# Folding the per-batch residual gates into the output and feed-forward weights, with per-batch weight reloads, GpSimd scaling and rewired semaphores

A Trainium2 kernel in raw Bass, reviewed for correctness before it was run.

## The reference

~~~python
import numpy as np
import jax
import jax.numpy as jnp
def _softmax(x, axis=-1):
    return jax.nn.softmax(x, axis=axis)
def _gelu(x):
    return jax.nn.gelu(x, approximate=True)
def _silu(x):
    return jax.nn.silu(x)
def _sigmoid(x):
    return jax.nn.sigmoid(x)
def _layernorm(x, axis=-1, eps=1e-05):
    m = jnp.mean(x, axis=axis, keepdims=True)
    v = jnp.var(x, axis=axis, keepdims=True)
    return (x - m) / jnp.sqrt(v + eps)
def _scatter_add(tgt, idx, src, axis=0):
    return tgt.at[idx].add(src)
def _segment_sum(src, seg, n):
    return jax.ops.segment_sum(src, seg, n)
kernel_name = 'mk_adaln_d1_jaxref_r2_ec4483'
def setup_inputs(seed: int=0):
    np.random.seed(seed)
    _w = jnp.asarray
    def _L0_attn_setup():
        import jax, jax.numpy as jnp
        import numpy as np
        B, S, DIN, DOUT, H, KVH = (2, 1024, 512, 512, 16, 16)
        HD = DOUT // H
        CB = 16
        CS = 16
        SB = 8
        TOPK = 2
        WIN = 128
        SCALE = 1.0 / np.sqrt(HD)
        def _rope(x, hd):
            b, s, d = x.shape
            xh = x.reshape(b, s, d // hd, hd)
            half = hd // 2
            inv = 1.0 / 10000.0 ** (jnp.arange(half, dtype=jnp.float32) * 2.0 / hd)
            ang = jnp.arange(s, dtype=jnp.float32)[:, None] * inv[None, :]
            cos = jnp.cos(ang)[None, :, None, :]
            sin = jnp.sin(ang)[None, :, None, :]
            x1, x2 = (xh[..., 0::2], xh[..., 1::2])
            out = jnp.stack([x1 * cos - x2 * sin, x1 * sin + x2 * cos], axis=-1)
            return out.reshape(b, s, d)
        def _masked_softmax(scores, mask):
            s = jnp.where(mask, scores, -jnp.inf)
            m = jnp.max(s, axis=-1, keepdims=True)
            m = jnp.where(jnp.isfinite(m), m, jnp.zeros_like(m))
            e = jnp.exp(s - m)
            den = jnp.sum(e, axis=-1, keepdims=True)
            return jnp.where(den > 0, e / jnp.where(den > 0, den, 1.0), jnp.zeros_like(e))
        key = jax.random.key(seed)
        ks = jax.random.split(key, 12)
        sc_in = 1.0 / np.sqrt(DIN)
        sc_out = 1.0 / np.sqrt(DOUT)
        return {'x': jax.random.normal(ks[0], (B, S, DIN), jnp.float32), 'Wq': jax.random.normal(ks[1], (DIN, DOUT), jnp.float32) * sc_in, 'Wk': jax.random.normal(ks[2], (DIN, KVH * HD), jnp.float32) * sc_in, 'Wv': jax.random.normal(ks[3], (DIN, KVH * HD), jnp.float32) * sc_in, 'Wo': jax.random.normal(ks[4], (DOUT, DOUT), jnp.float32) * sc_out, 'bo': jnp.zeros((DOUT,), jnp.float32), 'wk_comp': jax.random.normal(ks[5], (CB,), jnp.float32), 'wv_comp': jax.random.normal(ks[6], (CB,), jnp.float32), 'pe': jax.random.normal(ks[7], (CB, KVH * HD), jnp.float32), 'Wg': jax.random.normal(ks[8], (DIN, 3), jnp.float32) * sc_in, 'bg': jnp.zeros((3,), jnp.float32)}
    _L0_attn_in = _L0_attn_setup()
    def _L0_ffn_setup():
        import jax, jax.numpy as jnp
        import numpy as np
        B, S, D = (8, 2048, 512)
        E, R, K = (6, 16, 2)
        key = jax.random.key(seed)
        ks = jax.random.split(key, 9)
        sc = 0.02
        return {'x': jax.random.normal(ks[0], (B, S, D), jnp.float32), 'base_W': jax.random.normal(ks[1], (D, D), jnp.float32) * sc, 'base_b': jax.random.normal(ks[2], (D,), jnp.float32) * sc, 'shared_A': jax.random.normal(ks[3], (R, D), jnp.float32) * sc, 'shared_B': jax.random.normal(ks[4], (D, R), jnp.float32) * sc, 'routed_A': jax.random.normal(ks[5], (E, R, D), jnp.float32) * sc, 'routed_B': jax.random.normal(ks[6], (E, D, R), jnp.float32) * sc, 'router_W': jax.random.normal(ks[7], (E, D), jnp.float32) * sc, 'router_b': jax.random.normal(ks[8], (E,), jnp.float32) * sc}
    _L0_ffn_in = _L0_ffn_setup()
    _L0_c = _w((lambda *s: np.random.randn(*s).astype(np.float32) * 0.05)(8, 512))
    _L0_wmod = _w((lambda *s: np.random.randn(*s).astype(np.float32) * 0.05)(512, 6 * 512) * 512 ** (-0.5))
    _d = {'L0_attn_x': _L0_attn_in['x'], 'L0_attn_Wq': _L0_attn_in['Wq'], 'L0_attn_Wk': _L0_attn_in['Wk'], 'L0_attn_Wv': _L0_attn_in['Wv'], 'L0_attn_Wo': _L0_attn_in['Wo'], 'L0_attn_bo': _L0_attn_in['bo'], 'L0_attn_wk_comp': _L0_attn_in['wk_comp'], 'L0_attn_wv_comp': _L0_attn_in['wv_comp'], 'L0_attn_pe': _L0_attn_in['pe'], 'L0_attn_Wg': _L0_attn_in['Wg'], 'L0_attn_bg': _L0_attn_in['bg'], 'L0_ffn_base_W': _L0_ffn_in['base_W'], 'L0_ffn_base_b': _L0_ffn_in['base_b'], 'L0_ffn_shared_A': _L0_ffn_in['shared_A'], 'L0_ffn_shared_B': _L0_ffn_in['shared_B'], 'L0_ffn_routed_A': _L0_ffn_in['routed_A'], 'L0_ffn_routed_B': _L0_ffn_in['routed_B'], 'L0_ffn_router_W': _L0_ffn_in['router_W'], 'L0_ffn_router_b': _L0_ffn_in['router_b'], 'L0_c': _L0_c, 'L0_wmod': _L0_wmod}
    _x0 = _d['L0_attn_x']
    _d['L0_attn_x'] = jax.random.normal(jax.random.fold_in(jax.random.key(seed), 1), (8, 1024, 512), dtype=_x0.dtype)
    del _x0
    return _d
def reference(L0_attn_x, L0_attn_Wq, L0_attn_Wk, L0_attn_Wv, L0_attn_Wo, L0_attn_bo, L0_attn_wk_comp, L0_attn_wv_comp, L0_attn_pe, L0_attn_Wg, L0_attn_bg, L0_ffn_base_W, L0_ffn_base_b, L0_ffn_shared_A, L0_ffn_shared_B, L0_ffn_routed_A, L0_ffn_routed_B, L0_ffn_router_W, L0_ffn_router_b, L0_c, L0_wmod):
    def _L0_attn_ref(x, Wq, Wk, Wv, Wo, bo, wk_comp, wv_comp, pe, Wg, bg):
        import jax, jax.numpy as jnp
        import numpy as np
        B, S, DIN, DOUT, H, KVH = (2, 1024, 512, 512, 16, 16)
        HD = DOUT // H
        CB = 16
        CS = 16
        SB = 8
        TOPK = 2
        WIN = 128
        SCALE = 1.0 / np.sqrt(HD)
        def _rope(x, hd):
            b, s, d = x.shape
            xh = x.reshape(b, s, d // hd, hd)
            half = hd // 2
            inv = 1.0 / 10000.0 ** (jnp.arange(half, dtype=jnp.float32) * 2.0 / hd)
            ang = jnp.arange(s, dtype=jnp.float32)[:, None] * inv[None, :]
            cos = jnp.cos(ang)[None, :, None, :]
            sin = jnp.sin(ang)[None, :, None, :]
            x1, x2 = (xh[..., 0::2], xh[..., 1::2])
            out = jnp.stack([x1 * cos - x2 * sin, x1 * sin + x2 * cos], axis=-1)
            return out.reshape(b, s, d)
        def _masked_softmax(scores, mask):
            s = jnp.where(mask, scores, -jnp.inf)
            m = jnp.max(s, axis=-1, keepdims=True)
            m = jnp.where(jnp.isfinite(m), m, jnp.zeros_like(m))
            e = jnp.exp(s - m)
            den = jnp.sum(e, axis=-1, keepdims=True)
            return jnp.where(den > 0, e / jnp.where(den > 0, den, 1.0), jnp.zeros_like(e))
        b, s, _ = x.shape
        q = _rope(x @ Wq, HD)
        k = _rope(x @ Wk, HD)
        v = x @ Wv
        nb = (s - CB) // CS + 1
        kb = k[:, :nb * CS].reshape(b, nb, CB, -1) + pe[None, None]
        vb = v[:, :nb * CS].reshape(b, nb, CB, -1) + pe[None, None]
        ck = jnp.einsum('bnkd,k->bnd', kb, wk_comp)
        cv = jnp.einsum('bnkd,k->bnd', vb, wv_comp)
        q4 = q.reshape(b, s, H, HD).transpose(0, 2, 1, 3)
        k4 = k.reshape(b, s, KVH, HD).transpose(0, 2, 1, 3)
        v4 = v.reshape(b, s, KVH, HD).transpose(0, 2, 1, 3)
        ck4 = ck.reshape(b, nb, KVH, HD).transpose(0, 2, 1, 3)
        cv4 = cv.reshape(b, nb, KVH, HD).transpose(0, 2, 1, 3)
        sc = jnp.einsum('bhsd,bhnd->bhsn', q4, ck4) * SCALE
        comp_mask = (jnp.arange(nb) + 1) * CS <= jnp.arange(s)[:, None]
        a_comp = _masked_softmax(sc, comp_mask[None, None])
        out_comp = jnp.einsum('bhsn,bhnd->bhsd', a_comp, cv4).transpose(0, 2, 1, 3).reshape(b, s, DOUT)
        imp = sc.mean(axis=(1, 2))
        _, top_idx = jax.lax.top_k(imp, TOPK)
        pos = (top_idx * CS)[:, :, None] + jnp.arange(SB)[None, None, :]
        pos = pos.reshape(b, TOPK * SB)
        valid = pos < s
        posc = jnp.minimum(pos, s - 1)
        sel_k = jnp.take_along_axis(k, posc[..., None], axis=1) * valid[..., None]
        sel_v = jnp.take_along_axis(v, posc[..., None], axis=1) * valid[..., None]
        M = TOPK * SB
        ks4 = sel_k.reshape(b, M, KVH, HD).transpose(0, 2, 1, 3)
        vs4 = sel_v.reshape(b, M, KVH, HD).transpose(0, 2, 1, 3)
        ss = jnp.einsum('bhsd,bhmd->bhsm', q4, ks4) * SCALE
        causal_sel = jnp.arange(s)[None, :, None] >= pos[:, None, :]
        a_sel = _masked_softmax(ss, (causal_sel & valid[:, None, :])[:, None])
        out_sel = jnp.einsum('bhsm,bhmd->bhsd', a_sel, vs4).transpose(0, 2, 1, 3).reshape(b, s, DOUT)
        sw = jnp.einsum('bhsd,bhtd->bhst', q4, k4) * SCALE
        rows = jnp.arange(s)[:, None]
        cols = jnp.arange(s)[None, :]
        wmask = (cols <= rows) & (cols > rows - WIN)
        a_win = _masked_softmax(sw, wmask[None, None])
        out_win = jnp.einsum('bhst,bhtd->bhsd', a_win, v4).transpose(0, 2, 1, 3).reshape(b, s, DOUT)
        g = jax.nn.softmax(x @ Wg + bg, axis=-1)
        out = g[..., 0:1] * out_comp + g[..., 1:2] * out_sel + g[..., 2:3] * out_win
        return out @ Wo + bo
    def _L0_ffn_ref(x, base_W, base_b, shared_A, shared_B, routed_A, routed_B, router_W, router_b):
        import jax, jax.numpy as jnp
        import numpy as np
        B, S, D = (8, 2048, 512)
        E, R, K = (6, 16, 2)
        base_out = jax.lax.stop_gradient(jnp.einsum('bsi,oi->bso', x, base_W) + base_b)
        shared_out = jnp.einsum('bsr,or->bso', jnp.einsum('bsi,ri->bsr', x, shared_A), shared_B)
        logits = jnp.einsum('bsi,ei->bse', x, router_W) + router_b
        gate = jax.nn.softmax(logits, axis=-1)
        topk_w, topk_i = jax.lax.top_k(gate, K)
        sparse_w = jnp.sum(jax.nn.one_hot(topk_i, E, dtype=gate.dtype) * topk_w[..., None], axis=-2)
        sparse_w = sparse_w / (jnp.sum(sparse_w, axis=-1, keepdims=True) + 1e-06)
        h = jnp.einsum('bsi,eri->bser', x, routed_A)
        routed_outs = jnp.einsum('bser,eor->bseo', h, routed_B)
        routed_out = jnp.einsum('bseo,bse->bso', routed_outs, sparse_w)
        return base_out + shared_out + routed_out
    x = L0_attn_x
    mod = (_silu(L0_c) @ L0_wmod).reshape(L0_c.shape[0], 6, 1, -1)
    sa, ca, ga, sb, cb, gb = (mod[:, 0], mod[:, 1], mod[:, 2], mod[:, 3], mod[:, 4], mod[:, 5])
    ga = (2 * (ga >= 0) - 1) * jnp.maximum(jnp.abs(ga), 0.25)
    gb = (2 * (gb >= 0) - 1) * jnp.maximum(jnp.abs(gb), 0.25)
    h = _layernorm(x, axis=-1) * (1 + ca) + sa
    x = x + ga * _L0_attn_ref(h, L0_attn_Wq, L0_attn_Wk, L0_attn_Wv, L0_attn_Wo, L0_attn_bo, L0_attn_wk_comp, L0_attn_wv_comp, L0_attn_pe, L0_attn_Wg, L0_attn_bg)
    h = _layernorm(x, axis=-1) * (1 + cb) + sb
    x = x + gb * _L0_ffn_ref(h, L0_ffn_base_W, L0_ffn_base_b, L0_ffn_shared_A, L0_ffn_shared_B, L0_ffn_routed_A, L0_ffn_routed_B, L0_ffn_router_W, L0_ffn_router_b)
    return x
_drawn_inputs = setup_inputs
def setup_inputs(seed=0):
    import zlib
    import numpy as np
    out = dict(_drawn_inputs(seed))
    spreads = {'L0_attn_bo': (0.0, 0.376), 'L0_attn_bg': (0.0, 0.8)}
    factors = {'L0_ffn_base_b': 8.0,
     'L0_ffn_shared_A': 6.975,
     'L0_ffn_shared_B': 7.027,
     'L0_ffn_routed_A': 8.0,
     'L0_ffn_routed_B': 8.0,
     'L0_ffn_router_W': 8.0,
     'L0_ffn_router_b': 8.0}
    for name, (base, spread) in spreads.items():
        noise = np.random.default_rng([zlib.crc32(name.encode()), seed]).standard_normal(out[name].shape)
        drawn = base * np.exp(spread * noise) if base else spread * noise
        out[name] = jnp.asarray(drawn.astype(out[name].dtype))
    for name, factor in factors.items():
        out[name] = (out[name] * factor).astype(out[name].dtype)
    return out
~~~

## The kernel before

This version passed the check below.

Parts that the change does not touch are left out, as marked.

~~~python
from contextlib import ExitStack
import numpy as np
import concourse.bass as bass
from concourse import mybir
F32 = mybir.dt.float32
F32R = mybir.dt.float32r
BF16 = mybir.dt.bfloat16
U32 = mybir.dt.uint32
ALU = mybir.AluOpType
ACT = mybir.ActivationFunctionType
AX = mybir.AxisListType
P = 128
B, S, D = 8, 1024, 512
NT = S // P
NC = D // P
H, HD = 16, 32
CB, NB = 16, 64
SB, TOPK = 8, 2
NSEL = SB * TOPK
CS = NSEL + NB
E, R = 6, 16
NZ = R + E * R
SCALE = 1.0 / np.sqrt(HD)
NEG = -1e30
FLOOR = -1e29
EPS = 1e-5
C_ID, C_ROT, C_BLK, C_TOK, C_IO, C_WM, C_CM, C_END = np.cumsum(
# ... lines 28 to 47 left out
N_FIRST = 3 + P // CB + 7
C_UNITS = 4
SILU_STEPS = 3
GUARD_STEPS = 3 + 3 + 5 + 8 + 1
SETUP_V = GUARD_STEPS + 1
SETUP_G = 7
CS_STEPS = 9
G_STEPS = 3
B_STEPS = 5 + 8 * TOPK
R_STEPS = 16
SLOT_ORDER = [("HT", 1), ("Y", 0), ("Q", 1), ("H2T", 0), ("K", 1), ("Z", 0), ("G", 1), ("QT", 0), ("F", 1), ("KT", 0),
              ("ZT", 0), ("V", 0)]
TURN_ORDER = [("HT", 1), ("Y", 0), ("Q", 1), ("V", 0), ("K", 1), ("H2T", 0), ("QT", 1), ("KT", 0), ("G", 1), ("Z", 0),
# ... lines 61 to 65 left out
SETUP_UNITS = [(f"MOD{i}", 0, i % 2) for i in range(6)] + [("MODT", 0, 0)]
HEAD_UNITS = [("HT", 0, 2)] + [(u, t + (u == "HT"), bank) for t in range(NT - 1)
                               for u, bank in (("Q", 0), ("K", 1), ("G", 3), ("HT", 2), ("V", 0), ("QT", 1), ("KT", 2))]
TURN_UNITS = [u for u in segment_units(c2=False, a=True) if u[1] == NT - 1 and u[0] != "HT"]
SEGMENTS = {"pro": SETUP_UNITS + HEAD_UNITS + TURN_UNITS, "loop": segment_units(c2=True, a=True),
# ... lines 71 to 94 left out
WN_STEPS = 20
ZT_ROUND = 5
def tp_rounds(t):
    return len(tile_blocks(t)) // 4
TP_BATCH = sum(tp_rounds(t) for t in range(NT))
def tp_before(b, t):
    return TP_BATCH * b + sum(tp_rounds(u) for u in range(t))
def program(nc, x, wqkv, wo, wbt, wa, wb, cT, wmod, bo, bg, rb, wcomp, pe, pet, wg, const, gscr, out):
    with ExitStack() as ctx:
        def sb(name, shape, dt=F32):
            return ctx.enter_context(nc.sbuf_tensor(name, shape, dt))
        def sem(name):
            return ctx.enter_context(nc.semaphore(name))
# ... lines 108 to 199 left out
        ps_s = [ctx.enter_context(nc.psum_tensor(f"ps_s{i}", [P, 512], F32)) for i in range(3)]
        ps_m = [ctx.enter_context(nc.psum_tensor(f"ps_m{i}", [P, 512], F32)) for i in range(2)]
        ps_m += ps_s[1:]
        ps_t = ctx.enter_context(nc.psum_tensor("ps_t", [P, 4, P], F32))
        ps_o = ctx.enter_context(nc.psum_tensor("ps_o", [P, NC, P], F32))
        t_banks = [ps_t] + [ps_s[i][:].rearrange("p (k n) -> p k n", k=4) for i in range(2)]
        ps_c = ctx.enter_context(nc.psum_tensor("ps_c", [P, D], F32))
        d_first = sem("d_first")
        d_w = sem("d_w")
        d_mod = [sem("d_mod0"), sem("d_mod1")]
        d_xa = [sem("d_xa0"), sem("d_xa1")]
        d_xc = [sem("d_xc0"), sem("d_xc1")]
        d_scr = sem("d_scr")
        d_gbc = sem("d_gbc")
        d_out = sem("d_out")
        d_wqkv = sem("d_wqkv")
        started = sem("started")
        set_v, set_a, set_g = sem("set_v"), sem("set_a"), sem("set_g")
        m_full = [sem(f"m_full{i}") for i in range(4)]
# ... lines 219 to 232 left out
        rope_ok = sem("rope_ok")
        qsum_ok = sem("qsum_ok")
        g_ok, g_exp = sem("g_ok"), sem("g_exp")
        c_full, c_done = sem("c_full"), sem("c_done")
        ckp_ok = sem("ckp_ok")
        ckr_ok = sem("ckr_ok")
        ck_spread = sem("ck_spread")
        b_ok = sem("b_ok")
        xb_ok = sem("xb_ok")
        y_ok = sem("y_ok")
        r_ok, r_exp = sem("r_ok"), sem("r_exp")
        o_ok = sem("o_ok")
        modc_ok, moda_ok = sem("modc_ok"), sem("moda_ok")
        whi_ok, wlo_ok = sem("whi_ok"), sem("wlo_ok")
        hhi_ok, hlo_ok = sem("hhi_ok"), sem("hlo_ok")
        credited = (set_v, set_a, set_g, *m_full, *m_done, *s_full, *s_done, t_full, t_done, pv_done, o_done,
                    wmax_ok, wn_ok, cs_ok, cs_exp, cs_shift, cs_norm, lna, lnc, lnap, lncp, rope_ok, qsum_ok, g_ok, g_exp,
                    c_full, c_done, ckp_ok, ckr_ok, ck_spread, b_ok, xb_ok, y_ok, r_ok, r_exp, o_ok, modc_ok, moda_ok,
                    whi_ok, wlo_ok, hhi_ok, hlo_ok)
        def m_bank(seg, b, name, t):
            bank, _ = m_unit(seg, b, name, t)
            return ps_m[bank], m_done[bank]
        def m_free_at(seg, b, name, t):
            bank, before = m_unit(seg, b, name, t)
            return m_done[bank], before + 1
        def m_full_at(seg, b, name, t):
            bank, before = m_unit(seg, b, name, t)
            return m_full[bank], before + 2
        def m_done_at(seg, b, name, t):
            bank, before = m_unit(seg, b, name, t)
            return m_done[bank], before + 2
# ... lines 264 to 266 left out
        def _(sp):
# ... lines 268 to 270 left out
            sp.sem_inc(d_out, 16)
            sp.dma_start(cT_s[:], cT.rearrange("(c p) b -> p c b", p=P)).then_inc(d_first, 16)
            sp.dma_start(cst[:], const[:, 0:C_WM]).then_inc(d_first, 16)
            sp.dma_start(masks, const[:, C_WM:C_END]).then_inc(d_first, 16)
            n_first = 3
            def load_mod(i):
                if i >= 2:
                    bank, before = m_unit("pro", 0, f"MOD{i - 2}", 0)
                    sp.wait_ge(m_full[bank], before + 2)
                sp.dma_start(wm_ring[:, i % 2], wmod[:, i * D:(i + 1) * D].rearrange("(c p) n -> p c n", p=P)
                             ).then_inc(d_mod[i % 2], 16)
            load_mod(0)
            load_mod(1)
            for i in range(P // CB):
                sp.dma_start(wcol[i * CB:(i + 1) * CB, :], wcomp[1].rearrange("(p a) -> p a", a=1)).then_inc(d_first, 16)
                n_first += 1
            for dst, src in ((pe_s[:], pe), (bo_s, bo.partition_broadcast(B)), (bg_s[:], bg.partition_broadcast(P)),
# ... lines 288 to 290 left out
                             (peT[:], pet.rearrange("(c p) k -> p c k", p=P))):
                sp.dma_start(dst, src).then_inc(d_first, 16)
                n_first += 1
            assert n_first == N_FIRST
            def load_xa(T_former, b, t):
                if T_former is not None:
                    sp.wait_ge(rope_ok, 2 * T_former + 2)
                sp.dma_start(xa[:, t % 2, :], x[b, t * P:(t + 1) * P, :]).then_inc(d_xa[t % 2], 16)
            def load_xc(T, b, t):
                if t > 1:
                    sp.wait_ge(r_ok, R_STEPS * (T - 2) + 2)
                sp.dma_start(xc[:, t % 2, :], x[b, t * P:(t + 1) * P, :]).then_inc(d_xc[t % 2], 16)
            def load_gates(b):
                sp.wait_ge(o_ok, NT * b + 1)
                sp.wait_ge(d_scr, 16 * 3)
                for i in range(3):
                    sp.dma_start(gbc[:, i, :], gscr[i, b, :].partition_broadcast(P)).then_inc(d_gbc, 16)
            load_xa(None, 0, 0)
            load_xa(None, 0, 1)
            for i in range(3):
                sp.dma_start(w_stage[i], wqkv[:, i * D:(i + 1) * D].rearrange("(c p) n -> p c n", p=P)).then_inc(d_wqkv, 16)
            for i in range(2, 6):
                load_mod(i)
            sp.dma_start(wo_s[:], wo.rearrange("(c p) n -> p c n", p=P)).then_inc(d_w, 16)
            sp.dma_start(wbt_s[:], wbt.rearrange("(c p) n -> p c n", p=P)).then_inc(d_w, 16)
            sp.dma_start(wa_s[:], wa.rearrange("(c p) n -> p c n", p=P)).then_inc(d_w, 16)
            sp.dma_start(wb_s[:], wb).then_inc(d_w, 16)
            sp.wait_ge(set_v, GUARD_STEPS + 1)
            for i in range(3):
                sp.dma_start(gscr[i], gr[:, i, :]).then_inc(d_scr, 16)
            for t in range(2, NT):
                load_xa(t - 2, 0, t)
            load_xa(NT - 2, 1, 0)
            def batch(b, a):
                load_gates(b)
                load_xc(NT * b, b, 0)
                for s in range(1, NT + 1):
                    if s < NT:
                        load_xc(NT * b + s, b, s)
                    if a and s < NT:
                        load_xa(NT * b + NT + s - 2, b + 1, s)
                if a:
                    load_xa(NT * (b + 1) + NT - 2, (b + 2) % B, 0)
            with sp.Fori(0, B - 1) as b:
                batch(b, True)
            batch(B - 1, False)
            sp.wait_ge(d_out, 16 * (B * NT + 1))
            sp.wait_ge(d_scr, 48)
        @block.tensor
        def _(pe_):
            def m_target(seg, b, name, t):
                bank, _ = m_unit(seg, b, name, t)
                return ps_m[bank], m_full[bank]
# ... lines 344 to 352 left out
            pe_.wait_ge(*m_free_at("pro", 0, "MODT", 0))
            ps, full = m_target("pro", 0, "MODT", 0)
            pe_.wait_ge(*m_done_at("pro", 0, "MOD4", 0))
            pe_.wait_ge(*m_done_at("pro", 0, "MOD5", 0))
            for i in range(4):
                for c in range(NC):
                    k = (i * NC + c) * B
                    mm = pe_.transpose(ps[:, k:k + B], modr[:, i, c * P:(c + 1) * P], ident[0:B, 0:B])
            mm.then_inc(full, 1)
            pe_.wait_ge(d_w, 16 * 4)
            pe_.wait_ge(whi_ok, 4)
            pe_.wait_ge(wlo_ok, 4)
            pe_.wait_ge(set_v, SETUP_V + 1)
            def transpose_h(seg, b, t, T):
                pe_.wait_ge(*m_free_at(seg, b, "HT", t))
                ps, full = m_target(seg, b, "HT", t)
                pe_.wait_ge(lna, 4 * T + 5)
                for c in range(NC):
                    mm = pe_.transpose(ps[:, c * P:(c + 1) * P], xa[:, t % 2, c * P:(c + 1) * P], ident)
# ... lines 372 to 401 left out
            def compress(seg, b, t, T, batch_a):
                dst = ps_c[NB:P, :]
                if t == 0:
                    pe_.wait_ge(c_done, C_UNITS * batch_a + 1)
                    pe_.matmul(dst, pew[:, :], pe_s[:, :], start=True, stop=False, skip_group_check=True)
                pe_.wait_ge(*m_done_at(seg, b, "V", t))
                off = NB - 8 - 8 * t
                mm = pe_.matmul(dst, blkw[:, off:off + NB], v_s[:, t, :], start=False, stop=(t == NT - 1),
                                skip_group_check=True)
                if t == NT - 1:
                    mm.then_inc(c_full, 1)
            def importance(ba):
                pe_.wait_ge(c_done, C_UNITS * ba + 2)
                pe_.wait_ge(b_ok, B_STEPS * ba + 3)
                for c in range(NC):
                    mm = pe_.matmul(ps_c[0:1, 0:NB], qs[:, c:c + 1], ckn[:, c, :], start=(c == 0), stop=(c == NC - 1))
                mm.then_inc(c_full, 1)
            def spread_positions(ba):
                pe_.wait_ge(c_done, C_UNITS * ba + 3)
                pe_.wait_ge(b_ok, B_STEPS * ba + 6)
                pe_.matmul(ps_c[:, 0:2], ones[:, :], pos[:, :], start=True, stop=True).then_inc(c_full, 1)
            def select_values(ba):
                pe_.wait_ge(c_done, C_UNITS * ba + 4)
                pe_.wait_ge(b_ok, B_STEPS * ba + 5 + 3 * TOPK + 1)
                for j, v_tile in enumerate(v_tiles):
                    mm = pe_.matmul(ps_c[0:NSEL, :], onehot[:, j, :], v_tile[:, :], start=(j == 0), stop=(j == TOPK - 1))
                mm.then_inc(c_full, 1)
            def score_round(b, t, r):
                T = NT * b + t
# ... lines 431 to 501 left out
                    mm = pe_.matmul(ps_o[HD * j:HD * j + HD, c, :], src, pT[:, i % 3, k, :],
                                    start=(what == "prev"), stop=(what == "cs"),
                                    skip_group_check=True)
                mm.then_inc(pv_done, 1)
            def output(seg, b, t, chunks=range(NC)):
                ps, full = m_target(seg, b, "Y", t)
                if chunks[0] == 0:
                    pe_.wait_ge(*m_free_at(seg, b, "Y", t))
                    pe_.wait_ge(o_done, NT * b + t + 2)
                for c in chunks:
                    mm = pe_.matmul(ps[:], aT[:, c, :], wo_s[:, c, :], start=(c == 0), stop=(c == NC - 1))
                if c == NC - 1:
                    mm.then_inc(full, 1)
            def transpose_h2(seg, b, t):
                pe_.wait_ge(*m_free_at(seg, b, "H2T", t))
                ps, full = m_target(seg, b, "H2T", t)
                pe_.wait_ge(lnc, 4 * (NT * b + t) + 5)
                for c in range(NC):
                    mm = pe_.transpose(ps[:, c * P:(c + 1) * P], xc[:, t % 2, c * P:(c + 1) * P], ident)
                mm.then_inc(full, 1)
            def lora_down(seg, b, t):
                pe_.wait_ge(*m_free_at(seg, b, "Z", t))
                ps, full = m_target(seg, b, "Z", t)
                pe_.wait_ge(*m_done_at(seg, b, "H2T", t))
                for c in range(NC):
                    mm = pe_.matmul(ps[:, 0:NZ + E], h2T[:, c, :], wa_s[:, c, :], start=(c == 0), stop=(c == NC - 1))
                mm.then_inc(full, 1)
            def transpose_z(seg, b, t):
                pe_.wait_ge(*m_free_at(seg, b, "ZT", t))
                ps, full = m_target(seg, b, "ZT", t)
                pe_.wait_ge(r_ok, R_STEPS * (NT * b + t + 1) + 1)
                pe_.transpose(ps[0:NZ + 1, 0:P], zr[:, :], ident).then_inc(full, 1)
            def feed(seg, b, t, chunks=range(NC + 1)):
                ps, full = m_target(seg, b, "F", t)
                if chunks[0] == 0:
                    pe_.wait_ge(*m_free_at(seg, b, "F", t))
                for c in chunks:
                    if c < NC:
                        pe_.matmul(ps[:], h2T[:, c, :], wbt_s[:, c, :], start=(c == 0), stop=False)
                    else:
                        pe_.wait_ge(*m_done_at(seg, b, "ZT", t))
                        pe_.matmul(ps[:], zT[:, :], wb_s[:, :], start=False, stop=True).then_inc(full, 1)
            def slot(seg, b, s):
                c, a, t = seg != "pro", seg != "epi", s - 1
                ba = b + 1 if seg == "loop" else 0
                Ta = NT * ba + t
# ... lines 548 to 720 left out
        def _(act):
# ... lines 722 to 751 left out
            def copy_kT(seg, b, t):
                act.wait_ge(*m_full_at(seg, b, "KT", t))
                ps, done = m_bank(seg, b, "KT", t)
                act.activation(kT[:, :, t * P:(t + 1) * P], ps[:].rearrange("p (c n) -> p c n", c=NC), ACT.Copy
                               ).then_inc(done, 1)
            def gate_exp(Ta):
                act.wait_ge(g_ok, G_STEPS * Ta + 2)
                act.activation(gl[:, 3:6], gl[:, 0:3], ACT.Exp, bias=gl[:, 6:7], accum_out=gl[:, 7:8]).then_inc(g_exp, 1)
            def cs_copy(b, t, r):
                T = NT * b + t
# ... lines 762 to 767 left out
            def cs_exps(b, t):
                T = NT * b + t
# ... lines 770 to 773 left out
            def window_exp(b, t, r):
                T = NT * b + t
# ... lines 776 to 785 left out
            def copy_z(seg, b, t):
                act.wait_ge(*m_full_at(seg, b, "Z", t))
                ps, done = m_bank(seg, b, "Z", t)
                act.wait_ge(r_ok, R_STEPS * (NT * b + t) + 1)
                act.activation(zs[:, :], ps[:, 0:NZ + E], ACT.Copy).then_inc(done, 1)
            def router_exp(b, t):
                T = NT * b + t
                act.wait_ge(r_ok, R_STEPS * T + 3)
                act.activation(ro[:, 8:14], ro[:, 0:6], ACT.Exp, bias=ro[:, 6:7], accum_out=ro[:, 7:8]).then_inc(r_exp, 1)
            def copy_zT(seg, b, t):
                act.wait_ge(*m_full_at(seg, b, "ZT", t))
                ps, done = m_bank(seg, b, "ZT", t)
                act.activation(zT[:, :], ps[0:NZ + 1, 0:P], ACT.Copy).then_inc(done, 1)
            def probs_copy(b, t, i):
                n = tp_before(b, t) + i
# ... lines 801 to 807 left out
            def copy_cv(ba):
                act.wait_ge(c_full, C_UNITS * ba + 2)
                act.activation(csv[P - NB:P, :], ps_c[NB:P, :], ACT.Copy).then_inc(c_done, 1)
            def spread_ck(ba):
                act.wait_ge(b_ok, B_STEPS * ba + 3)
                for j in range(4):
                    rows = slice(HD * j, HD * j + HD)
                    act.activation(csk[rows, :, CS * j + NSEL:CS * j + CS], ckn[rows, :, :], ACT.Copy).then_inc(ck_spread, 1)
            def copy_selv(ba):
                act.wait_ge(c_full, C_UNITS * ba + 5)
                act.activation(csv[0:NSEL, :], ps_c[0:NSEL, :], ACT.Copy).then_inc(c_done, 1)
            def store(b, t):
                act.wait_ge(o_ok, NT * b + t + 2)
                act.dma_start(out[b, t * P:(t + 1) * P, :], t1[:]).then_inc(d_out, 16)
            def slot(seg, b, s):
                c, a, t = seg != "pro", seg != "epi", s - 1
                ba = b + 1 if seg == "loop" else 0
                Ta = NT * ba + t
                if c and s > 1:
                    cs_copy(b, s, 0)
                if a:
                    h_scaled(seg, b, t, "HT", hT, mod_a, moda_ok, ba + 1)
                    act.wait_ge(*m_done_at(seg, b, "HT", t))
                    split_h(Ta)
                if c and s == 1:
# ... lines 833 to 864 left out
                if c:
                    for i in range(tp_rounds(s)):
                        probs_copy(b, s, i)
                        if i == ZT_ROUND + 1:
                            copy_zT(seg, b, t)
                    copy_out(b, s)
                if a:
                    copy_v(seg, b, t)
                if c:
                    store(b, t)
            def turn(seg, b):
                c2, t = seg != "pro", NT - 1
                ba = b + 1 if seg == "loop" else 0
                Ta = NT * ba + t
                if c2:
                    h_scaled(seg, b, t, "HT", hT, mod_a, moda_ok, ba + 1)
                    act.wait_ge(*m_done_at(seg, b, "HT", t))
                    split_h(Ta)
                for r in range(4, 7):
# ... lines 884 to 901 left out
                spread_ck(ba)
                copy_selv(ba)
                cs_copy(ba, 0, 0)
                cs_copy(ba, 0, 1)
                if c2:
                    copy_zT(seg, b, t)
                cs_copy(ba, 0, 2)
                cs_copy(ba, 0, 3)
                if c2:
                    store(b, t)
            def last(seg, b):
                t = NT - 1
                h_scaled(seg, b, t, "H2T", h2T, mod_c, modc_ok, b + 1)
                copy_z(seg, b, t)
                router_exp(b, t)
                copy_zT(seg, b, t)
                store(b, t)
            act.wait_ge(*m_full_at("pro", 0, "MODT", 0))
            ps, done = m_bank("pro", 0, "MODT", 0)
            v = ps[:, 0:4 * NC * B].rearrange("p (m c b) -> p m c b", m=4, c=NC)
            for i in range(4):
                ins = act.activation(modT[:, i], v[:, i], ACT.Copy, bias=float(i % 2))
            ins.then_inc(done, 1)
            act.wait_ge(d_scr, 48)
            def head(t):
                h_scaled("pro", 0, t + 1, "HT", hT, mod_a, moda_ok, 1)
                copy_v("pro", 0, t)
                act.wait_ge(*m_done_at("pro", 0, "HT", t + 1))
                split_h(t + 1)
                gate_exp(t)
                copy_qT("pro", 0, t)
                copy_kT("pro", 0, t)
            h_scaled("pro", 0, 0, "HT", hT, mod_a, moda_ok, 1)
            act.wait_ge(*m_done_at("pro", 0, "HT", 0))
            split_h(0)
            for t in range(NT - 1):
# ... lines 938 to 947 left out
        def _(gp):
            gp.memset(power[:], -0.5).then_inc(set_g, 1)
            gp.memset(csp[:], 0.0).then_inc(set_g, 1)
            gp.memset(csv[:], 0.0).then_inc(set_g, 1)
            gp.memset(onehot[:], 0.0).then_inc(set_g, 1)
            gp.memset(csk[:], 0.0).then_inc(set_g, 1)
            gp.memset(ones[:], 1.0).then_inc(set_g, 1)
            gp.memset(zr[:], 1.0).then_inc(set_g, 1)
            gp.wait_ge(set_g, SETUP_G + 1)
            def deviation_a(Ta):
                gp.wait_ge(lna, 4 * Ta + 4)
                gp.tensor_tensor(vea[:, 1:2], vea[:, 0:1], power[:], ALU.pow).then_inc(lnap, 1)
            def deviation_c(T):
                gp.wait_ge(lnc, 4 * T + 4)
                gp.tensor_tensor(vec[:, 1:2], vec[:, 0:1], power[:], ALU.pow).then_inc(lncp, 1)
            def rotate(seg, b, t, Ta, name, dst):
                gp.wait_ge(*m_done_at(seg, b, name, t))
                gp.tensor_tensor(dst[:], dst[:], rbf[:], ALU.add).then_inc(rope_ok, 1)
            def cs_subtract(b, t):
                T = NT * b + t
                gp.wait_ge(cs_ok, CS_STEPS * T + 4)
                for w, (lo, hi) in enumerate(parts):
                    v = css[:, :, lo:hi]
                    gp.tensor_tensor(v, v, cm[:, w, :].unsqueeze(2).broadcast_to([P, H, hi - lo]), ALU.subtract
                                     ).then_inc(cs_shift, 1)
            def cs_normalise(b, t):
                T = NT * b + t
                gp.wait_ge(cs_ok, CS_STEPS * T + CS_STEPS + 1)
                for lo, n, w in ((0, NSEL, 2), (P - NB, NB, 3)):
                    v = csp[:, :, lo:lo + n]
                    gp.tensor_tensor(v, v, cden[:, w, :].unsqueeze(2).broadcast_to([P, H, n]), ALU.mult
                                     ).then_inc(cs_norm, 1)
            def split_h(Ta):
                gp.wait_ge(hhi_ok, Ta + 2)
                gp.tensor_tensor(h_lo[:], hT[:], h_hi[:], ALU.subtract).then_inc(hlo_ok, 1)
            def residual_in(b, t):
                gp.wait_ge(d_xc[t % 2], 16 * (4 * b + t // 2 + 1))
                if t == 0:
                    gp.wait_ge(d_gbc, 16 * (3 * b + 3))
                gp.tensor_tensor(xc[:, t % 2, :], xc[:, t % 2, :], gbc[:, 2, :], ALU.add).then_inc(xb_ok, 1)
            def weigh_keys(seg, b, t, Ta):
                gp.wait_ge(*m_done_at(seg, b, "KT", t))
                gp.tensor_tensor(ra[:].rearrange("p (c m k) -> p c m k", c=NC, k=CB),
                                 kT[:, :, t * P:(t + 1) * P].rearrange("p c (m k) -> p c m k", k=CB),
                                 wrow[:].unsqueeze(1).unsqueeze(1).broadcast_to([P, NC, P // CB, CB]), ALU.mult
                                 ).then_inc(ckp_ok, 1)
            def slot(seg, b, s, c1, prefetch):
                c2, a, t = seg != "pro", seg != "epi", s - 1
# ... lines 996 to 1002 left out
                    rotate(seg, b, t, Ta, "Q", ra)
                if c2:
                    residual_in(b, t)
                if c1 and s < NT:
                    cs_subtract(b, s)
                if a and s == 1:
                    rotate(seg, b, t, Ta, "K", kr)
                if c2:
                    deviation_c(NT * b + t)
                if a and s > 1:
                    rotate(seg, b, t, Ta, "Q", ra)
                    rotate(seg, b, t, Ta, "K", kr)
                if c1 and s < NT:
                    cs_normalise(b, s)
                if a:
                    weigh_keys(seg, b, t, Ta)
                if c1 and s == NT:
                    deviation_a(Ta + 1)
                    cs_subtract(ba, 0)
                if prefetch:
                    deviation_a(Ta + 1)
            gp.wait_ge(d_first, 16 * (N_FIRST))
            deviation_a(0)
            deviation_a(1)
            split_h(0)
            for t in range(NT - 1):
                rotate("pro", 0, t, t, "Q", ra)
# ... lines 1030 to 1041 left out
        def _(dve):
# ... lines 1043 to 1061 left out
            for k, i in enumerate((2, 5)):
                if k == 1:
                    for j in range(3):
                        dve.wait_ge(whi_ok, j + 2)
                        dve.tensor_tensor(w_lo[:, j], w_stage[j], w_hi[:, j], ALU.subtract).then_inc(wlo_ok, 1)
                dve.wait_ge(*m_full_at("pro", 0, f"MOD{i}", 0))
                ps, done = m_bank("pro", 0, f"MOD{i}", 0)
                dve.tensor_copy(gpart[:, 0, :], ps[0:B, :]).then_inc(done, 1)
                dve.wait_ge(*m_done_at("pro", 0, f"MOD{i}", 0))
                setup(dve.tensor_scalar(gpart[:, 1, :], gpart[:, 0, :], 0.0, 2.0, ALU.is_ge, ALU.mult))
                setup(dve.tensor_scalar(gpart[:, 1, :], gpart[:, 1, :], -1.0, None, ALU.add))
# ... lines 1073 to 1115 left out
            def gates_soft(seg, b, t, Ta, part):
                if part == 1:
                    dve.wait_ge(g_exp, Ta + 2)
                    dve.reciprocal(gl[:, 7:8], gl[:, 7:8]).then_inc(g_ok, 1)
                    dve.wait_ge(g_ok, G_STEPS * Ta + 3)
                    dve.tensor_scalar(gates[:, t, :], gl[:, 3:6], gl[:, 7:8], None, ALU.mult).then_inc(g_ok, 1)
                    return
                dve.wait_ge(*m_full_at(seg, b, "G", t))
                ps, done = m_bank(seg, b, "G", t)
                dve.tensor_tensor(gl[:, 0:3], ps[:, 0:3], bg_s[:], ALU.add).then_inc(done, 1)
                dve.wait_ge(*m_done_at(seg, b, "G", t))
                dve.tensor_reduce(gl[:, 6:7], gl[:, 0:3], AX.X, ALU.max, negate=True).then_inc(g_ok, 1)
            def window_max(b, t, r):
                T = NT * b + t
# ... lines 1130 to 1136 left out
            def window_norm(b, t, half):
                T = NT * b + t
# ... lines 1139 to 1152 left out
            def cs_max(b, t):
                T = NT * b + t
# ... lines 1155 to 1160 left out
            def cs_factor(b, t):
                T = NT * b + t
                base = CS_STEPS * T
                dve.wait_ge(cs_exp, 2 * T + 3)
                for w, (lo, n) in enumerate(((0, NSEL), (P - NB, NB))):
                    dve.tensor_reduce(cden[:, w, :], csp[:, :, lo:lo + n], AX.X, ALU.add).then_inc(cs_ok, 1)
                dve.wait_ge(cs_ok, base + 6)
                dve.tensor_scalar(cden[:, 0:2, :], cden[:, 0:2, :], 1e-30, None, ALU.max).then_inc(cs_ok, 1)
                dve.wait_ge(cs_ok, base + 7)
                dve.reciprocal(cden[:, 2:4, :], cden[:, 0:2, :]).then_inc(cs_ok, 1)
                dve.wait_ge(cs_ok, base + 8)
                for w, g in ((2, 1), (3, 0)):
                    dve.tensor_scalar(cden[:, w, :], cden[:, w, :], gates[:, t, g:g + 1], None, ALU.mult).then_inc(cs_ok, 1)
            def residual(seg, b, t):
                T = NT * b + t
                dve.wait_ge(*m_full_at(seg, b, "Y", t))
                ps, done = m_bank(seg, b, "Y", t)
                if t == 0:
                    dve.wait_ge(d_gbc, 16 * (3 * b + 3))
                dve.wait_ge(o_ok, T + 1)
                dve.wait_ge(d_out, 16 * (T + 1))
                dve.tensor_tensor(t1[:], ps[:], gbc[:, 0, :], ALU.mult).then_inc(done, 1)
                dve.wait_ge(*m_done_at(seg, b, "Y", t))
                dve.wait_ge(xb_ok, T + 2)
                dve.tensor_tensor(x1[:], t1[:], xc[:, t % 2, :], ALU.add).then_inc(y_ok, 1)
                dve.wait_ge(y_ok, T + 2)
                ln_stats(x1[:], stc, mvc, vec, lnc, T)
            def router(seg, b, t, part):
                T = NT * b + t
                base = R_STEPS * T
                n = [0 if part == 0 else 2]
                def step(ins):
                    n[0] += 1
                    ins.then_inc(r_ok, 1)
                    if n[0] != 2:
                        dve.wait_ge(r_ok, base + n[0] + 1)
                if part == 0:
                    dve.wait_ge(*m_done_at(seg, b, "Z", t))
                    step(dve.tensor_tensor(ro[:, 0:E], zs[:, NZ:NZ + E], rb_s[:], ALU.add))
                    step(dve.tensor_reduce(ro[:, 6:7], ro[:, 0:E], AX.X, ALU.max, negate=True))
                    return
                dve.wait_ge(r_exp, T + 2)
                step(dve.reciprocal(ro[:, 15:16], ro[:, 7:8]))
                step(dve.tensor_scalar(ro[:, 16:16 + E], ro[:, 8:8 + E], ro[:, 15:16], None, ALU.mult))
# ... lines 1205 to 1217 left out
                step(dve.tensor_copy(zr[:, 0:R], zs[:, 0:R]))
                step(dve.tensor_tensor(zr[:, R:NZ].rearrange("p (e r) -> p e r", e=E),
                                       zs[:, R:NZ].rearrange("p (e r) -> p e r", e=E),
                                       ro[:, 32:32 + E].unsqueeze(2).broadcast_to([P, E, R]), ALU.mult))
                assert n[0] == R_STEPS
            def final(seg, b, t):
                T = NT * b + t
                dve.wait_ge(*m_full_at(seg, b, "F", t))
                ps, done = m_bank(seg, b, "F", t)
                dve.tensor_tensor(t1[:], ps[:], gbc[:, 1, :], ALU.mult).then_inc(done, 1)
                dve.wait_ge(*m_done_at(seg, b, "F", t))
                dve.tensor_tensor(t1[:], x1[:], t1[:], ALU.add).then_inc(o_ok, 1)
            def sum_keys(Ta, t):
                dve.wait_ge(ckp_ok, Ta + 2)
                nb = P // CB
                dve.tensor_reduce(ckn[:, :, nb * t:nb * t + nb], ra[:].rearrange("p (c m k) -> p c m k", c=NC, k=CB),
                                  AX.X, ALU.add).then_inc(ckr_ok, 1)
            def finish_keys(ba):
                dve.wait_ge(ckr_ok, NT * ba + NT + 1)
                dve.tensor_tensor(ckn[:], ckn[:], pewT[:].unsqueeze(2).broadcast_to([P, NC, NB]), ALU.add).then_inc(b_ok, 1)
            def sum_queries(ba):
                dve.wait_ge(qsum_ok, NT * ba + NT + 1)
                dve.tensor_reduce(qs[:], qsum[:], AX.X, ALU.add).then_inc(b_ok, 1)
            def choose(ba):
                base = B_STEPS * ba
                dve.wait_ge(c_full, C_UNITS * ba + 3)
                dve.tensor_copy(imp[:], ps_c[0:1, 0:NB]).then_inc(c_done, 1)
                dve.wait_ge(c_done, C_UNITS * ba + 3)
                hold()
                dve.max(top[:], imp[:]).then_inc(b_ok, 1)
                dve.wait_ge(b_ok, base + 4)
                hold()
                dve.max_index(topi[:], top[:], imp[:]).then_inc(b_ok, 1)
                dve.wait_ge(b_ok, base + 5)
                dve.tensor_scalar(pos[:], topi[:, 0:2], float(CB), None, ALU.mult).then_inc(b_ok, 1)
            def gather(ba):
                base = B_STEPS * ba
                dve.wait_ge(c_full, C_UNITS * ba + 4)
                dve.tensor_copy(posb[:], ps_c[:, 0:2]).then_inc(c_done, 1)
                dve.wait_ge(c_done, C_UNITS * ba + 4)
                hold()
                first = [dve.value_load(topi[0:1, j:j + 1], min_val=0, max_val=NB - 1) for j in range(TOPK)]
                for j in range(TOPK):
                    own, tile = slice(SB * j, SB * j + SB), bass.ds(first[j] // (P // CB), 1)
                    dve.tensor_copy(v_tiles[j][:], v_s[:, tile, :].squeeze(1)).then_inc(b_ok, 1)
                    dve.tensor_copy(tokj[:, j, :], token[:, tile, own].squeeze(1)).then_inc(b_ok, 1)
                    dve.wait_ge(b_ok, base + 8 + 3 * j)
                    dve.tensor_scalar(onehot[:, j, own], tokj[:, j, :], posb[:, j:j + 1], None, ALU.is_equal
                                      ).then_inc(b_ok, 1)
                for j in range(TOPK):
                    own = slice(SB * j, SB * j + SB)
                    for i in range(4):
                        rows = slice(HD * i, HD * i + HD)
                        dve.tensor_copy(csk[rows, :, CS * i + SB * j:CS * i + SB * j + SB],
                                        kT[rows, :, bass.ds(first[j] * CB, SB)]).then_inc(b_ok, 1)
                    dve.tensor_scalar(csmask[:, :, own], token[:, :, own], posb[:, j:j + 1], NEG, ALU.is_lt, ALU.mult
                                      ).then_inc(b_ok, 1)
            def slot(seg, b, s):
                c, a, t = seg != "pro", seg != "epi", s - 1
# ... lines 1277 to 1401 left out
def kernel(L0_attn_x, L0_attn_Wq, L0_attn_Wk, L0_attn_Wv, L0_attn_Wo, L0_attn_bo, L0_attn_wk_comp, L0_attn_wv_comp,
# ... lines 1403 to 1428 left out
    ins = {k: nc.dram_tensor(f"{k}_in", a.shape, mybir.dt.from_np(a.dtype), kind="ExternalInput").ap()
           for k, a in arrays.items()}
    gscr = nc.dram_tensor("gate_rows", [3, B, D], F32, kind="Internal").ap()
    out = nc.dram_tensor("out", [B, S, D], F32, kind="ExternalOutput").ap()
# ... lines 1433 to 1436 left out
~~~

## The change

The two AdaLN gates used to be applied by VectorE to every tile after the output projection and after the feed-forward product. This version multiplies `wo_s`, `wbt_s` and `wb_s` by the batch's gates once per batch on GpSimd, after a fresh DMA of the unscaled weights. `residual` and `final` then each become a single addition straight from PSUM. `o_ok` and `y_ok` are dropped, and bank semaphores, `xb_ok` and the new `wo_ok` and `wf_ok` carry the ordering.

~~~diff
--- before.py
+++ after.py
@@ -205,8 +205,9 @@
         t_banks = [ps_t] + [ps_s[i][:].rearrange("p (k n) -> p k n", k=4) for i in range(2)]
         ps_c = ctx.enter_context(nc.psum_tensor("ps_c", [P, D], F32))
         d_first = sem("d_first")
         d_w = sem("d_w")
+        d_wo, d_wf = sem("d_wo"), sem("d_wf")
         d_mod = [sem("d_mod0"), sem("d_mod1")]
         d_xa = [sem("d_xa0"), sem("d_xa1")]
         d_xc = [sem("d_xc0"), sem("d_xc1")]
         d_scr = sem("d_scr")
@@ -238,17 +239,16 @@
         ckr_ok = sem("ckr_ok")
         ck_spread = sem("ck_spread")
         b_ok = sem("b_ok")
         xb_ok = sem("xb_ok")
-        y_ok = sem("y_ok")
+        wo_ok, wf_ok = sem("wo_ok"), sem("wf_ok")
         r_ok, r_exp = sem("r_ok"), sem("r_exp")
-        o_ok = sem("o_ok")
         modc_ok, moda_ok = sem("modc_ok"), sem("moda_ok")
         whi_ok, wlo_ok = sem("whi_ok"), sem("wlo_ok")
         hhi_ok, hlo_ok = sem("hhi_ok"), sem("hlo_ok")
         credited = (set_v, set_a, set_g, *m_full, *m_done, *s_full, *s_done, t_full, t_done, pv_done, o_done,
                     wmax_ok, wn_ok, cs_ok, cs_exp, cs_shift, cs_norm, lna, lnc, lnap, lncp, rope_ok, qsum_ok, g_ok, g_exp,
-                    c_full, c_done, ckp_ok, ckr_ok, ck_spread, b_ok, xb_ok, y_ok, r_ok, r_exp, o_ok, modc_ok, moda_ok,
+                    c_full, c_done, ckp_ok, ckr_ok, ck_spread, b_ok, xb_ok, wo_ok, wf_ok, r_ok, r_exp, modc_ok, moda_ok,
                     whi_ok, wlo_ok, hhi_ok, hlo_ok)
         def m_bank(seg, b, name, t):
             bank, _ = m_unit(seg, b, name, t)
             return ps_m[bank], m_done[bank]
@@ -300,38 +300,47 @@
                 if t > 1:
                     sp.wait_ge(r_ok, R_STEPS * (T - 2) + 2)
                 sp.dma_start(xc[:, t % 2, :], x[b, t * P:(t + 1) * P, :]).then_inc(d_xc[t % 2], 16)
             def load_gates(b):
-                sp.wait_ge(o_ok, NT * b + 1)
+                sp.wait_ge(xb_ok, NT * b + 1)
                 sp.wait_ge(d_scr, 16 * 3)
                 for i in range(3):
                     sp.dma_start(gbc[:, i, :], gscr[i, b, :].partition_broadcast(P)).then_inc(d_gbc, 16)
+            def load_out():
+                sp.dma_start(wo_s[:], wo.rearrange("(c p) n -> p c n", p=P)).then_inc(d_wo, 16)
+            def load_feed():
+                sp.dma_start(wbt_s[:], wbt.rearrange("(c p) n -> p c n", p=P)).then_inc(d_wf, 16)
+                sp.dma_start(wb_s[:], wb).then_inc(d_wf, 16)
             load_xa(None, 0, 0)
             load_xa(None, 0, 1)
             for i in range(3):
                 sp.dma_start(w_stage[i], wqkv[:, i * D:(i + 1) * D].rearrange("(c p) n -> p c n", p=P)).then_inc(d_wqkv, 16)
             for i in range(2, 6):
                 load_mod(i)
-            sp.dma_start(wo_s[:], wo.rearrange("(c p) n -> p c n", p=P)).then_inc(d_w, 16)
-            sp.dma_start(wbt_s[:], wbt.rearrange("(c p) n -> p c n", p=P)).then_inc(d_w, 16)
+            load_out()
+            load_feed()
             sp.dma_start(wa_s[:], wa.rearrange("(c p) n -> p c n", p=P)).then_inc(d_w, 16)
-            sp.dma_start(wb_s[:], wb).then_inc(d_w, 16)
             sp.wait_ge(set_v, GUARD_STEPS + 1)
             for i in range(3):
                 sp.dma_start(gscr[i], gr[:, i, :]).then_inc(d_scr, 16)
             for t in range(2, NT):
                 load_xa(t - 2, 0, t)
             load_xa(NT - 2, 1, 0)
+            load_gates(0)
             def batch(b, a):
-                load_gates(b)
                 load_xc(NT * b, b, 0)
                 for s in range(1, NT + 1):
                     if s < NT:
                         load_xc(NT * b + s, b, s)
                     if a and s < NT:
                         load_xa(NT * b + NT + s - 2, b + 1, s)
                 if a:
                     load_xa(NT * (b + 1) + NT - 2, (b + 2) % B, 0)
+                    load_gates(b + 1)
+                    sp.wait_ge(*m_full_at("loop", b, "Y", NT - 1))
+                    load_out()
+                    sp.wait_ge(*m_full_at("loop", b, "F", NT - 1))
+                    load_feed()
             with sp.Fori(0, B - 1) as b:
                 batch(b, True)
             batch(B - 1, False)
             sp.wait_ge(d_out, 16 * (B * NT + 1))
@@ -358,9 +367,9 @@
                 for c in range(NC):
                     k = (i * NC + c) * B
                     mm = pe_.transpose(ps[:, k:k + B], modr[:, i, c * P:(c + 1) * P], ident[0:B, 0:B])
             mm.then_inc(full, 1)
-            pe_.wait_ge(d_w, 16 * 4)
+            pe_.wait_ge(d_w, 16)
             pe_.wait_ge(whi_ok, 4)
             pe_.wait_ge(wlo_ok, 4)
             pe_.wait_ge(set_v, SETUP_V + 1)
             def transpose_h(seg, b, t, T):
@@ -507,8 +516,10 @@
                 ps, full = m_target(seg, b, "Y", t)
                 if chunks[0] == 0:
                     pe_.wait_ge(*m_free_at(seg, b, "Y", t))
                     pe_.wait_ge(o_done, NT * b + t + 2)
+                    if t == 0:
+                        pe_.wait_ge(wo_ok, NC * (b + 1) + 1)
                 for c in chunks:
                     mm = pe_.matmul(ps[:], aT[:, c, :], wo_s[:, c, :], start=(c == 0), stop=(c == NC - 1))
                 if c == NC - 1:
                     mm.then_inc(full, 1)
@@ -534,8 +545,10 @@
             def feed(seg, b, t, chunks=range(NC + 1)):
                 ps, full = m_target(seg, b, "F", t)
                 if chunks[0] == 0:
                     pe_.wait_ge(*m_free_at(seg, b, "F", t))
+                    if t == 0:
+                        pe_.wait_ge(wf_ok, (NC + 1) * (b + 1) + 1)
                 for c in chunks:
                     if c < NC:
                         pe_.matmul(ps[:], h2T[:, c, :], wbt_s[:, c, :], start=(c == 0), stop=False)
                     else:
@@ -815,10 +828,10 @@
                     act.activation(csk[rows, :, CS * j + NSEL:CS * j + CS], ckn[rows, :, :], ACT.Copy).then_inc(ck_spread, 1)
             def copy_selv(ba):
                 act.wait_ge(c_full, C_UNITS * ba + 5)
                 act.activation(csv[0:NSEL, :], ps_c[0:NSEL, :], ACT.Copy).then_inc(c_done, 1)
-            def store(b, t):
-                act.wait_ge(o_ok, NT * b + t + 2)
+            def store(seg, b, t):
+                act.wait_ge(*m_done_at(seg, b, "F", t))
                 act.dma_start(out[b, t * P:(t + 1) * P, :], t1[:]).then_inc(d_out, 16)
             def slot(seg, b, s):
                 c, a, t = seg != "pro", seg != "epi", s - 1
                 ba = b + 1 if seg == "loop" else 0
@@ -870,9 +883,9 @@
                     copy_out(b, s)
                 if a:
                     copy_v(seg, b, t)
                 if c:
-                    store(b, t)
+                    store(seg, b, t)
             def turn(seg, b):
                 c2, t = seg != "pro", NT - 1
                 ba = b + 1 if seg == "loop" else 0
                 Ta = NT * ba + t
@@ -907,16 +920,16 @@
                     copy_zT(seg, b, t)
                 cs_copy(ba, 0, 2)
                 cs_copy(ba, 0, 3)
                 if c2:
-                    store(b, t)
+                    store(seg, b, t)
             def last(seg, b):
                 t = NT - 1
                 h_scaled(seg, b, t, "H2T", h2T, mod_c, modc_ok, b + 1)
                 copy_z(seg, b, t)
                 router_exp(b, t)
                 copy_zT(seg, b, t)
-                store(b, t)
+                store(seg, b, t)
             act.wait_ge(*m_full_at("pro", 0, "MODT", 0))
             ps, done = m_bank("pro", 0, "MODT", 0)
             v = ps[:, 0:4 * NC * B].rearrange("p (m c b) -> p m c b", m=4, c=NC)
             for i in range(4):
@@ -976,8 +989,18 @@
                 for lo, n, w in ((0, NSEL, 2), (P - NB, NB, 3)):
                     v = csp[:, :, lo:lo + n]
                     gp.tensor_tensor(v, v, cden[:, w, :].unsqueeze(2).broadcast_to([P, H, n]), ALU.mult
                                      ).then_inc(cs_norm, 1)
+            def scale_out(b):
+                gp.wait_ge(d_wo, 16 * (b + 1))
+                gp.wait_ge(d_gbc, 16 * (3 * b + 3))
+                for c in range(NC):
+                    gp.tensor_tensor(wo_s[:, c, :], wo_s[:, c, :], gbc[:, 0, :], ALU.mult).then_inc(wo_ok, 1)
+            def scale_feed(b):
+                gp.wait_ge(d_wf, 32 * (b + 1))
+                for c in range(NC):
+                    gp.tensor_tensor(wbt_s[:, c, :], wbt_s[:, c, :], gbc[:, 1, :], ALU.mult).then_inc(wf_ok, 1)
+                gp.tensor_tensor(wb_s[:, :], wb_s[:, :], gbc[0:NZ + 1, 1, :], ALU.mult).then_inc(wf_ok, 1)
             def split_h(Ta):
                 gp.wait_ge(hhi_ok, Ta + 2)
                 gp.tensor_tensor(h_lo[:], hT[:], h_hi[:], ALU.subtract).then_inc(hlo_ok, 1)
             def residual_in(b, t):
@@ -1008,16 +1031,19 @@
                 if a and s == 1:
                     rotate(seg, b, t, Ta, "K", kr)
                 if c2:
                     deviation_c(NT * b + t)
+                if c2 and s == 1:
+                    scale_feed(b)
                 if a and s > 1:
                     rotate(seg, b, t, Ta, "Q", ra)
                     rotate(seg, b, t, Ta, "K", kr)
                 if c1 and s < NT:
                     cs_normalise(b, s)
                 if a:
                     weigh_keys(seg, b, t, Ta)
                 if c1 and s == NT:
+                    scale_out(ba)
                     deviation_a(Ta + 1)
                     cs_subtract(ba, 0)
                 if prefetch:
                     deviation_a(Ta + 1)
@@ -1174,17 +1200,13 @@
             def residual(seg, b, t):
                 T = NT * b + t
                 dve.wait_ge(*m_full_at(seg, b, "Y", t))
                 ps, done = m_bank(seg, b, "Y", t)
-                if t == 0:
-                    dve.wait_ge(d_gbc, 16 * (3 * b + 3))
-                dve.wait_ge(o_ok, T + 1)
-                dve.wait_ge(d_out, 16 * (T + 1))
-                dve.tensor_tensor(t1[:], ps[:], gbc[:, 0, :], ALU.mult).then_inc(done, 1)
+                if t:
+                    dve.wait_ge(*m_done_at(seg, b, "F", t - 1))
+                dve.wait_ge(xb_ok, T + 2)
+                dve.tensor_tensor(x1[:], ps[:], xc[:, t % 2, :], ALU.add).then_inc(done, 1)
                 dve.wait_ge(*m_done_at(seg, b, "Y", t))
-                dve.wait_ge(xb_ok, T + 2)
-                dve.tensor_tensor(x1[:], t1[:], xc[:, t % 2, :], ALU.add).then_inc(y_ok, 1)
-                dve.wait_ge(y_ok, T + 2)
                 ln_stats(x1[:], stc, mvc, vec, lnc, T)
             def router(seg, b, t, part):
                 T = NT * b + t
                 base = R_STEPS * T
@@ -1223,11 +1245,10 @@
             def final(seg, b, t):
                 T = NT * b + t
                 dve.wait_ge(*m_full_at(seg, b, "F", t))
                 ps, done = m_bank(seg, b, "F", t)
-                dve.tensor_tensor(t1[:], ps[:], gbc[:, 1, :], ALU.mult).then_inc(done, 1)
-                dve.wait_ge(*m_done_at(seg, b, "F", t))
-                dve.tensor_tensor(t1[:], x1[:], t1[:], ALU.add).then_inc(o_ok, 1)
+                dve.wait_ge(d_out, 16 * (T + 1))
+                dve.tensor_tensor(t1[:], ps[:], x1[:], ALU.add).then_inc(done, 1)
             def sum_keys(Ta, t):
                 dve.wait_ge(ckp_ok, Ta + 2)
                 nb = P // CB
                 dve.tensor_reduce(ckn[:, :, nb * t:nb * t + nb], ra[:].rearrange("p (c m k) -> p c m k", c=NC, k=CB),
~~~

## The check

The check is the build for the chip, then a run in the instruction-level simulator with its race detector on. The run must end, and the outputs must be finite and agree with the reference within bounds. The ways it can end:

A. it passes
B. a data race: two accesses to the same memory (SBUF, PSUM or DRAM) that nothing orders, a PSUM bank conflict among them
C. a semaphore race: a wait that different increments can meet, or an increment or clear that is not ordered with a wait and can change what the wait sees
D. deadlock or hang: instructions wait on each other for ever, whether the build finds the cycle, the simulator stops, or the run times out
E. NaN or inf turns up in an output or on the way
F. wrong values: finite, but they differ from the reference by more than the check allows
G. a read of memory that was never written or still holds another tile's data, or an access out of bounds
H. the build refuses the kernel: no space, an operand or instruction that the hardware rules do not allow, or a check of the builder such as low-precision accumulation
I. the chip stops the program with an error

## The review, before the run

**Algebra and layout.** `wo_s[p, c, n]` is scaled along n by `gbc[:, 0, :]`, which holds the same row on every partition, so aT·(Wo·ga) equals ga·(attn·Wo). The ga·bo term still enters through `gbc[:, 2, :]` in `residual_in`. `wb_s` has NZ+1 = 113 rows, including the base-bias row fed by the ones column of `zr`. Scaling it and `wbt_s` by gb covers the base, shared and routed terms. Reordering the multiplications should cost only rounding error.

**`wo_s`.**
- Writers are the DMA (`d_wo`) and `scale_out`; the reader is PE `output`.
- `load_out` runs once in the prologue and once per loop trip 0..6, which is 8 loads.
- `scale_out(ba)` runs in the prologue turn and in 7 loop turns, and waits `16 * (b + 1)`.
- PE waits `NC * (b + 1) + 1` at t = 0: credit 1 plus 4 per batch.
- The reload waits for `m_full_at("loop", b, "Y", NT - 1)`, so every earlier read of `wo_s` is finished.

**`wbt_s`, `wb_s`.**
- Two DMAs give 32 per batch against the wait `32 * (b + 1)`.
- Five scalings match `(NC + 1) * (b + 1) + 1`.
- The reload waits for the full of F at tile 7, whose increment is on the `wb_s` matmul, the last reader.
- PE's `d_w` wait falls to 16 because only `wa_s` remains on that semaphore.

**`gbc`.**
- VectorE no longer reads it.
- `load_gates(b+1)` waits `xb_ok >= NT*(b+1)+1`, so all eight `residual_in` of batch b are done.
- `scale_out(b)` and `scale_feed(b)` are complete by then. Y(b,0) and F(b,0) waited on them, and `deviation_c(b,1)`, which precedes the last `residual_in` on GpSimd, needs F(b,0) done through `residual(b,1)`.

**`xc`.** Tiles 0 and 1 load with no `r_ok` wait; the old `o_ok` wait in `load_gates` protected them. Now SP waits for the full of F(b,7) before the next batch's `load_xc`. PE issues that after both H2T transposes, which follow the normalising writes. This is safe.

**`x1`: the least trusted place.** `residual` waits for F(t−1) only `if t:`. For t = 0 the reader to beat is `final(b-1,7)`.
- ACT waits `m_done` of that F in `store` at the end of the turn.
- ACT's `copy_out` for tile (b,0) must come later, since the turn ends with the tile's `cs_copy` calls and `store`.
- PE's Y(b,0) waits `o_done`, and VectorE waits for Y. The order holds through that chain, in the epilogue too, where no HT unit helps.
- The same chain covers `stc`, `mvc` and `vec`.

**`t1`.** `final` waits `d_out >= 16*(T+1)`: the initial 16 plus T finished stores. `store` waits for F's `m_done`, now attached to the instruction that writes `t1`. One store is in flight at a time.

**RAW inside `residual`.** The `x1` write increments `done`, and `m_done_at(... "Y", t)` is awaited before `ln_stats`. PSUM units still get exactly one done each.

**Deadlock.**
- `scale_out(ba)` needs `load_gates`, which needs `residual_in(b,7)`, earlier in the same GpSimd turn.
- It also needs Y(b,7), which PE issues near the start of the turn and which needs nothing GpSimd does afterwards.
- `scale_feed(b)` needs F(b−1,7), whose `deviation_c` is already past.
- SP previously stalled until `final(b-1,7)`; it now stalls until that tile's F, which is no later.
- Moving the `d_out` wait from `residual` to `final` only makes it later.

**Semaphores.** `wo_ok` and `wf_ok` are in `credited`. Bank increments are serialised by PE's free-waits, so each `wait_ge` has one meaning. SP already waited on `m_full` in `load_mod`.

**Legality.** GpSimd touches only SBUF, each VectorE add has one PSUM input, and no new buffers appear. The Trainium skill page on PSUM allows one PSUM tensor input per VectorE instruction.

**Residual doubt.** A left-out line could still name `o_ok` or `y_ok`, wait for 64 on `d_w`, or give the weights a narrower dtype than float32.

Chances: A 86%, B 5%, C 1%, D 3%, E 0.5%, F 2%, G 0.5%, H 1.5%, I 0.5%.

Forecast: A

## The result

The version passed the check. It also gave the right result on a Trainium2 chip.

## An earlier try

An earlier version of this change failed with a data race:

~~~text
RaceCondition: Single-core race (core 0)
WRITE(x1) without proper synchronization with prior op READ(x1) which is DVE instruction #5295, but this WRITE is only synchronized with DVE instructions through #5294.
Prior Instruction I-12575 : DVE TensorTensor wait:S[d_out]>=1008 out=[dt.float32@t1_set:[[512, 128], [1, 512]]] in=[dt.float32@ps_m1_set:[[512, 128], [1, 512]], dt.float32@x1_set:[[512, 128], [1, 512]]] op=AluOpType.add  update:S[m_done1]++1
Current Instruction I-12578 : DVE TensorTensor wait:S[xb_ok]>=65 out=[dt.float32@x1_set:[[512, 128], [1, 512]]] in=[dt.float32@ps_m0_set:[[512, 128], [1, 512]], dt.float32@xc_set+512:[[1024, 128], [1, 512]]] op=AluOpType.add  update:S[m_done0]++1
~~~

From that version to this one:

~~~diff
--- before.py
+++ after.py
@@ -1195,18 +1195,20 @@
                 dve.wait_ge(cs_ok, base + 7)
                 dve.reciprocal(cden[:, 2:4, :], cden[:, 0:2, :]).then_inc(cs_ok, 1)
                 dve.wait_ge(cs_ok, base + 8)
                 for w, g in ((2, 1), (3, 0)):
                     dve.tensor_scalar(cden[:, w, :], cden[:, w, :], gates[:, t, g:g + 1], None, ALU.mult).then_inc(cs_ok, 1)
             def residual(seg, b, t):
                 T = NT * b + t
                 dve.wait_ge(*m_full_at(seg, b, "Y", t))
                 ps, done = m_bank(seg, b, "Y", t)
+                if t:
+                    dve.wait_ge(*m_done_at(seg, b, "F", t - 1))
                 dve.wait_ge(xb_ok, T + 2)
                 dve.tensor_tensor(x1[:], ps[:], xc[:, t % 2, :], ALU.add).then_inc(done, 1)
                 dve.wait_ge(*m_done_at(seg, b, "Y", t))
                 ln_stats(x1[:], stc, mvc, vec, lnc, T)
             def router(seg, b, t, part):
                 T = NT * b + t
                 base = R_STEPS * T
                 n = [0 if part == 0 else 2]
                 def step(ins):
~~~

## Why

**`x1` across tiles is the riskiest place, and the earlier try decides it.** `final` of tile t−1 is the last reader of `x1`, and `residual` of tile t overwrites it. Both run on VectorE. The old `residual` held this with `dve.wait_ge(o_ok, T + 1)`, and the change deletes `o_ok`.

The report can be counted out:
- `S[d_out]>=1008` is 16·(T+1) with T = 62, so the read is `final` of batch 7, tile 6.
- `S[xb_ok]>=65` is T+2 with T = 63, so the write is `residual` of batch 7, tile 7. The offset `xc_set+512` agrees, since 7 % 2 = 1.
- The write was synchronised through #5294, and the read is #5295.

The printed lines suggest why the report falls at the tail. In a loop slot HT leads bank 1 and F is the last unit of bank 1. PE's `m_free_at` for the next HT therefore waits for F's done before Y. `last` has no HT. Tile 7's `copy_out(b, s)` also stands before `store(seg, b, t)` of tile 6 on ScalarE, so `o_done` says nothing about that `final`. No race is reported for batch 7's tiles 1 to 6, and which wait covers them is not shown.

The repair is `dve.wait_ge(*m_done_at(seg, b, "F", t - 1))`. In `final` the increment `.then_inc(done, 1)` now sits on the very add that reads `x1` and writes `t1`. It cannot hang, because `final` of tile t−1 precedes `residual` of tile t on VectorE: the old `o_ok` wait in `residual` already asked for that `final`, and in the report I-12575 comes before I-12578.

**Tile 0 has no explicit wait.** In code order, ScalarE's turn ends with `store`, which waits for F's done. Tile 0's `copy_out` follows, then PE's Y behind `o_done`, then VectorE. The passing run found no race there, though some lines of the chain are left out.

**`t1`.** The store waits for F's done. The next `final` waits `d_out >= 16 * (T + 1)`, the starting 16 plus T finished stores. Leaving the done on a separate earlier multiply would let the store read too soon (not run).

**Weights.**
- Eight `load_out` calls give `d_wo` 128, and batch 7 waits 16·8 = 128.
- Eight `load_feed` calls give `d_wf` 256, and batch 7 waits 32·8 = 256.
- `wo_ok` begins at credit 1 and gains 4 per batch. PE waits `NC * (b + 1) + 1`, the exact total.
- `wf_ok` gains 5 against `(NC + 1) * (b + 1) + 1`.
- The reloads wait for the fulls of Y and F of tile 7, after their last reading matmuls. Waiting on tile 6 instead would let the DMA overwrite weights still in use (not run).

**`gbc`.** SP now waits `xb_ok >= NT * b + 1`, which counts `residual_in`. `scale_out` and `scale_feed` of the same batch are earlier on GpSimd. PE also waited for both before Y and F of tile 0.

**`xc`.** Tiles 0 and 1 have no `r_ok` wait. SP's wait for F of tile 7 now stands before the next batch's first load, in place of the old `o_ok` wait.

**Numbers.** Scaling a weight's columns by the gate commutes with the product, apart from rounding. The check and the chip both agreed.

**Not settled:** whether the race would change values on a chip (not run), which left-out lines cover the other epilogue tiles, and the effect on speed.

## On a chip

This version also gave the right result on a Trainium2 chip. Whether the earlier try's unordered overwrite of `x1` would show on a chip is not run. The Trainium skill page on VectorE perf modes measures stale data only for a read after a write between unsynchronised VectorE instructions; for a write after a read, as here, nothing is shown.

## The review in hindsight

The forecast was right. The deciding step was naming `x1` "the least trusted place" and asking what orders `residual` behind the previous `final`, once with the new wait for t > 0 and once without it for t = 0. The earlier try failed on that very buffer. The remark that in the epilogue "no HT unit helps" pointed to the segment where the race was reported.

The review took the `if t:` wait as given and did not say what would happen without it. The printed order in ScalarE's `slot`, `copy_out(b, s)` before `store(seg, b, t)`, shows that the tile 0 chain does not extend to later tiles; the earlier try's race shows that the wait is needed at the tail.

The deadlock section has one small gap. It says `load_gates` needs `residual_in`, but SP also passes `load_xa(NT * (b + 1) + NT - 2, ...)` and its `rope_ok` wait first. With one credit that wait asks for tile 6's Q rotation, which GpSimd does in slot 7, before `scale_out` in slot 8. It is safe, but it was not checked.

## What to carry to other kernels

When a semaphore is removed, list every buffer its waits protected, including overwrites of a buffer whose last reader is on the same engine. Here `o_ok` ordered the store of `t1`, the reuse of `x1`, the reload of `gbc` and the first two `xc` loads of a batch, and the earlier try lost only the second. Test each replacement in the first and last trips and the epilogue, where units that order things by accident in the steady loop are absent. Put the replacement wait on an increment carried by the last reading instruction itself, or by a later compute instruction of its engine.
